# A change to a kernel

A Trainium2 kernel in raw Bass. Each change is traced through the code before it is run; then its result is given, and at the end why.

## The inputs

The reference program's inputs, by name, type and shape:

~~~text
x: float32 [4, 256, 256]
itok_BxS_13_99985: int32 [4, 256]
ctx_2048: float32 [4, 256, 256]
L0_attn_Wq: float32 [256, 256]
L0_attn_Wk: float32 [256, 256]
L0_attn_Wv: float32 [256, 256]
L0_attn_Wb: float32 [256, 16]
L0_attn_bb: float32 [16]
L0_attn_Wo: float32 [256, 256]
L0_ffn_router_weight: float32 [16, 256]
L0_ffn_router_bias: float32 [16]
L0_ffn_gate_up_proj: float32 [16, 256, 512]
L0_ffn_gate_up_proj_bias: float32 [16, 512]
L0_ffn_down_proj: float32 [16, 256, 256]
L0_ffn_down_proj_bias: float32 [16, 256]
L1_attn_wqkv: float32 [768, 256]
L1_attn_wg: float32 [256, 256]
L1_attn_wo: float32 [256, 256]
L1_attn_gn_weight: float32 [4]
L1_attn_gn_bias: float32 [4]
L1_xattn_w: float32 [256]
L1_xattn_u: float32 [256]
L1_ffn_sim_matrix: float32 [256, 32]
L1_ffn_gates: float32 [32]
L1_ffn_w_q: float32 [32, 64, 256]
L1_ffn_w_k: float32 [32, 64, 256]
L1_ffn_w_v: float32 [32, 64, 256]
L1_ffn_o_weights: float32 [32, 64, 256]
~~~

## The kernel

This version passes the check below. Parts that the changes do not touch are left out, as marked.

~~~python
from contextlib import ExitStack
import numpy as np
import concourse.bass as bass
from concourse import mybir
from concourse.alu_op_type import AluOpType as ALU
ACT = mybir.ActivationFunctionType
F32 = mybir.dt.float32
BF16 = mybir.dt.bfloat16
F32R = mybir.dt.float32r
I32 = mybir.dt.int32
AX = mybir.AxisListType.X
P = 128
NB, T, C = 4, 256, 256
TB = T // P
CC = C // P
H, D = 16, 16
NP = H // 2
Q = 32
# ... lines 19 to 24 left out
class Link:
    def __init__(self, eng, sem, per, it):
        self.eng, self.sem, self.per, self.it, self.n = eng, sem, per, it, 0
    def __call__(self, ins, behind=0):
        self.n += 1
        ins.then_inc(self.sem, 1)
        self.eng.wait_ge(self.sem, self.it * self.per + self.n - behind)
    def wait(self):
        self.eng.wait_ge(self.sem, self.it * self.per + self.n)
    def close(self):
        assert self.n == self.per, ("links", self.n, self.per)
def apart(eng, passed):
    eng.sem_inc(passed, 1)
def deferred(eng, stage, norm):
    stage(0, False)
    with eng.Fori(1, NB) as b:
        stage(b, True)
    norm(NB - 1)
def constants():
# ... lines 44 to 73 left out
    out["average"] = np.kron(np.eye(2, dtype=f32), np.full((64, 64), 1.0 / 64, f32))
# ... lines 75 to 80 left out
def build(nc, io, consts, out, debug=None):
    with ExitStack() as ctx:
        def sb(name, shape, dt=F32):
            return ctx.enter_context(nc.sbuf_tensor(name, shape, dt))
        ps = ctx.enter_context(nc.psum_tensor("ps", [P, 8 * 512], F32))
        def bank(n, k=1):
            return ps[:, 512 * n:512 * (n + k)]
        g = {
            "ident": sb("ident", [P, P]), "neg_half": sb("neg_half", [P, 8]),
            "xn": sb("xn", [P, NB, TB, C]), "xt": sb("xt", [P, CC, NB * T]),
            "ct": sb("ct", [P, NB, CC, T]),
        }
        g["passed"] = ctx.enter_context(nc.semaphore("passed"))
        g["ready"] = ctx.enter_context(nc.semaphore("ready"))
        g["norm_sems"] = [ctx.enter_context(nc.semaphore(f"norm_{n}")) for n in ("var_s", "rstd_s", "ys_s", "turn_s", "xt_s", "link_s")]
        def layer(run, stage):
            run(nc, io, consts, bank, g, out)
            if debug != stage or stage == "all":
                return True
            with nc.semaphore("finish") as finish, nc.Block() as block:
                @block.sync
                def _(sp):
                    sp.dma_start(out.rearrange("b (t p) c -> p b t c", p=P), g["xn"][:]).then_inc(finish, 16)
# ... lines 104 to 107 left out
        with ExitStack() as early:
# ... lines 109 to 111 left out
            with ExitStack() as later:
# ... lines 113 to 116 left out
                for run, stage in ((layer1_retention, "attn1"), (layer1_recurrence, "wkv"), (layer1_mixed_experts, "all")):
                    if not layer(run, stage):
# ... lines 119 to 122 left out
    def sem(name):
        return ctx.enter_context(nc.semaphore(f"{tag}_{name}"))
# ... lines 125 to 130 left out
def layer0_attention_in(nc, io, consts, bank, g, sb, sem, dram):
    ident, xn, xt, neg_half = (g[n] for n in ("ident", "xn", "xt", "neg_half"))
# ... lines 133 to 195 left out
    HG = H // NG
# ... lines 197 to 200 left out
    norm = Norm(nc, g, sb, bank(6), 0)
# ... lines 202 to 208 left out
    with nc.Block() as block:
        def run(**stages):
# ... lines 211 to 214 left out
            def beside_solve(i, stage, third):
                for name, *at in stage:
# ... lines 217 to 248 left out
            for stage in BESIDE_SOLVE[:SCORED]:
                beside_solve(0, stage, True)
# ... lines 251 to 366 left out
        def _(dve):
# ... lines 368 to 371 left out
            plink, flink, blink = (Link(dve, link, per, 0) for link, per in (
                (project_link, PROJECT_LINKS), (front_link, FRONT_LINKS), (back_link, BACK_LINKS)))
            def project(i, n):
                if n == 0:
                    if plink.n:
                        plink.close()
# ... lines 378 to 404 left out
            def turn(i, n):
                if n == 0:
                    if flink.n:
                        flink.close()
# ... lines 409 to 426 left out
            def residual(b, c):
                if c == 0:
                    if blink.n:
                        blink.close()
# ... lines 431 to 434 left out
                for gr in range(NG):
# ... lines 436 to 438 left out
                    gn = gain[rows, 1 - t, hs].rearrange("p (h a) -> p h a", a=1).broadcast_to([Q, HG, D])
                    blink(nc.vector.tensor_tensor(rhs[rows, hs, :], src, gn, ALU.mult))
                    nc.vector.tensor_tensor(rhs[rows, hs, :], rhs[rows, hs, :], v[rows, t, hs, :], ALU.add).then_inc(rhs_s, 1)
            def weigh(i):
# ... lines 443 to 445 left out
                flink(nc.vector.reciprocal(gtmp[:], gtmp[:]))
# ... lines 447 to 484 left out
            def outputs(b, n):
                if n == 1:
                    dve.wait_ge(ot_psum, b + 1)
                    ot = bank(6, 2).rearrange("p (t h d) -> p t h d", t=TB, h=H)
                    blink(nc.vector.reciprocal(rden[:], ot[:, :, :, D]))
# ... lines 490 to 498 left out
            plink.close()
            flink.close()
            blink.close()
# ... lines 502 to 694 left out
class Norm:
    def __init__(self, nc, g, sb, out_bank, before, links_before=None):
        self.nc, self.bank = nc, out_bank
        self.xn, self.xt, self.ident, self.neg_half, self.passed = (g[n] for n in ("xn", "xt", "ident", "neg_half", "passed"))
        self.y, self.ys = sb("y", [P, TB, C]), sb("ys", [P, TB, C])
        self.stats, self.mv, self.rstd = sb("stats", [P, TB, 6]), sb("mv", [P, TB, 2]), sb("rstd", [P, TB])
        self.var_s, self.rstd_s, self.ys_s, self.turn_s, self.xt_s, self.link_s = g["norm_sems"]
        self.before = NB * before
# ... lines 703 to 722 left out
def norm_measure(norm, dve, b):
    nc = norm.nc
    link = Link(dve, norm.link_s, 3, norm.links_before + b)
    for t in range(TB):
        st = nc.vector.bn_stats(norm.stats[:, t, :], norm.y[:, t, :])
    link(st)
# ... lines 729 to 731 left out
    link(ag)
# ... lines 733 to 740 left out
def norm_keep(norm, dve, b):
    dve.wait_ge(norm.ys_s, b + (norm.before + 1))
    apart(dve, norm.passed)
    norm.nc.vector.tensor_copy(norm.xn[:, b], norm.ys[:]).then_inc(norm.link_s, 1)
    dve.wait_ge(norm.link_s, (b + (norm.links_before + 1)) * 3)
# ... lines 746 to 748 left out
def layer0_experts_by_token_in(nc, io, bank, g, sb, sem, dram):
    E, VOCAB = NB, 12500
    SHARE = VOCAB // E
    ident, xn, xt, ct = (g[n] for n in ("ident", "xn", "xt", "ct"))
# ... lines 753 to 759 left out
    norm = Norm(nc, g, sb, bank(6), 1)
    ctx_in, ids_in, ct_psum, ct_s, mask_s = (sem(n) for n in ("ctx_in", "ids_in", "ct_psum", "ct_s", "mask_s"))
    z_psum, z_s, sz_s, hid_s, y_psum, y_s = (sem(n) for n in ("z_psum", "z_s", "sz_s", "hid_s", "y_psum", "y_s"))
    with nc.Block() as block:
# ... lines 764 to 769 left out
        def _(act):
# ... lines 771 to 773 left out
            def stage(b, before):
                for e in range(E):
                    act.wait_ge(z_s, b * E + e + 1 + E)
                    nc.scalar.activation(sz[:, e], z[:, e], ACT.Silu).then_inc(sz_s, 1)
                    if before and e == E - 1:
                        norm.scalar(act, b - 1)
            deferred(act, stage, lambda b: norm.scalar(act, b))
        @block.vector
        def _(dve):
# ... lines 783 to 794 left out
            dve.sem_inc(y_s, 1)
            def stage(b, before):
                def keep(e):
                    dve.wait_ge(z_psum, b * E + e + 1)
                    m = mask[:, e:e + 1, bass.ds(b * T, T)].broadcast_to([P, 2, T])
                    nc.vector.tensor_tensor(z[:, e].rearrange("p (f t) -> p f t", f=2), bank(e).rearrange("p (f t) -> p f t", f=2),
                                            m, ALU.mult).then_inc(z_s, 1)
                def gate(e):
                    dve.wait_ge(sz_s, b * E + e + 1)
                    dve.wait_ge(y_psum, b + 1)
                    nc.vector.tensor_tensor(hid[:, e].rearrange("p f t -> p (f t)"), sz[:, e], z[:, e], ALU.mult).then_inc(hid_s, 1)
                if before:
                    norm_measure(norm, dve, b - 1)
                keep(0)
                if before:
                    norm_scale(norm, dve, b - 1)
                for e in range(1, E):
                    keep(e)
                    gate(e - 1)
                    if before and e == 1:
                        norm_keep(norm, dve, b - 1)
                gate(E - 1)
                dve.wait_ge(y_psum, b + 2)
                y2 = bank(4, 2).rearrange("p (t c) -> p t c", t=TB)[:, :, 0:C]
                nc.vector.tensor_tensor(norm.y[:], y2, xn[:, b], ALU.add).then_inc(y_s, 1)
                dve.wait_ge(y_s, b + 2)
            deferred(dve, stage, lambda b: norm.vector(dve, b))
# ... lines 822 to 826 left out
        def _(pe):
# ... lines 828 to 835 left out
            def stage(b, before):
                for e in range(E):
                    pe.wait_ge(z_s, b * E + e + 1)
                    for f in range(2):
                        for k in range(CC):
                            mm = nc.tensor.matmul(bank(e)[:, f * T:f * T + T], ct[:, e, k, f * P:f * P + P], xt[:, k, bass.ds(b * T, T)],
                                                  start=(k == 0), stop=(k == CC - 1))
                    mm.then_inc(z_psum, 1)
                if before:
                    norm.tensor(pe, b - 1)
                pe.wait_ge(y_s, b + 1)
                for e in range(E):
                    pe.wait_ge(hid_s, b * E + e + 1)
                    for t in range(TB):
                        for f in range(2):
                            mm = nc.tensor.matmul(bank(4 + t)[:, 0:C], hid[:, e, f, t * P:t * P + P], ct[:, e, f, :],
                                                  start=(e == 0 and f == 0), stop=(e == E - 1 and f == 1))
                mm.then_inc(y_psum, 1)
            deferred(pe, stage, lambda b: norm.tensor(pe, b))
# ... lines 855 to 876 left out
def layer0_experts_by_router_in(nc, io, consts, bank, g, sb, sem, dram):
# ... lines 878 to 880 left out
    ident, xn, xt, neg_half, passed = (g[n] for n in ("ident", "xn", "xt", "neg_half", "passed"))
# ... lines 882 to 897 left out
    norm = Norm(nc, g, sb, bank(6), 2)
    stats, mv, rstd = sb("norm_stats", [P, NT, 6]), sb("norm_mv", [P, NT, 2]), sb("norm_rstd", [P, NT])
    rt_psum, rt_s, lg_psum, score_s, st_psum, st_s, bd_psum = (
        sem(n) for n in ("rt_psum", "rt_s", "lg_psum", "score_s", "st_psum", "st_s", "bd_psum"))
    gate_psum, up_psum, gate_s, sig_s, gs_s, up_s, hid_s, down_psum, acc_s = (
        sem(n) for n in ("gate_psum", "up_psum", "gate_s", "sig_s", "gs_s", "up_s", "hid_s", "down_psum", "acc_s"))
    route_s, stage_s, link_s = sem("route_s"), sem("stage_s"), sem("link_s")
    x_high_s, x_rest_s, w_high_s, w_rest_s, hid_high_s, hid_rest_s = (
        sem(n) for n in ("x_high_s", "x_rest_s", "w_high_s", "w_rest_s", "hid_high_s", "hid_rest_s"))
# ... lines 907 to 921 left out
    with nc.Block() as block:
# ... lines 923 to 971 left out
        def _(dve):
# ... lines 973 to 1001 left out
            route(nc.vector.reciprocal(count[:], count[:]))
# ... lines 1003 to 1006 left out
            def stage(x, e):
                if type(x) is not int or x:
                    dve.wait_ge(acc_s, x * 4)
                apart(dve, passed)
                nc.vector.tensor_copy(score2[:, e:e + 1], score[:, bass.ds(x, 1), :])
                nc.vector.tensor_copy(bias2[:, e:e + 1], gubt[:, bass.ds(x, 1), :]).then_inc(stage_s, 1)
                dve.wait_ge(stage_s, x * 2 + 1)
                nc.vector.tensor_scalar(bias2[:, e, 2:4], bias2[:, e, 2:4], 1.0, None, ALU.add).then_inc(stage_s, 1)
            stage(0, 0)
            def expert(x, e, first, last):
# ... lines 1017 to 1057 left out
                if first:
                    dve.wait_ge(bd_psum, 1)
                    nc.vector.tensor_tensor(acc[:].rearrange("p b t c -> p (b t c)"), bank(4, 4),
                                            xn[:].rearrange("p b t c -> p (b t c)"), ALU.add).then_inc(acc_s, 4)
# ... lines 1062 to 1064 left out
                if not last:
                    stage(x + 1, 1 - e)
# ... lines 1067 to 1075 left out
            link = Link(dve, link_s, 2, 0)
# ... lines 1077 to 1079 left out
            link(st)
            for n in range(NT):
                ag = nc.vector.bn_aggr(mv[:, n], stats[:, n])
            link(ag)
            nc.vector.tensor_scalar(rstd[:], mv[:, :, 1], LN_EPS, None, ALU.add).then_inc(norm.var_s, NB)
            dve.wait_ge(norm.rstd_s, norm.before + NB)
            for b in range(NB):
                for t in range(TB):
                    n = TB * b + t
                    sc = nc.vector.tensor_scalar(xn[:, b, t], acc[:, b, t], mv[:, n, 0:1], rstd[:, n:n + 1], ALU.subtract, ALU.mult)
# ... lines 1090 to 1108 left out
        def _(pe):
# ... lines 1110 to 1136 left out
                def project(n):
                    half, w = n // 2, n % 2
                    part = slice(half * HT, half * HT + HT)
                    pe.wait_ge(up_s, x * UNITS + n + 1)
                    for kind, done in ((0, gate_psum), (1, up_psum)):
                        col = slice(kind * F + w * P, kind * F + w * P + P)
                        for k in range(CC):
                            for a, b in ((w_high, x_high), (w_high, x_rest), (w_rest, x_high)):
                                mm = nc.tensor.matmul(bank(2 * (n % 2) + kind), a[:, e, k, col], b[:, k, part],
                                                      start=(k == 0 and b is x_high and a is w_high),
                                                      stop=(k == CC - 1 and a is w_rest))
                        mm.then_inc(done, 1)
                def down(x, e, k):
                    if k == 0:
                        pe.wait_ge(w_rest_s, x * 3 + 3)
                    pe.wait_ge(acc_s, x * 4 + k + 1)
                    pe.wait_ge(hid_rest_s, x * UNITS + (4 if k < 2 else 6))
                    for t in (2 * k, 2 * k + 1):
                        for w in range(2):
                            for a, b in ((hid_high, w_high), (hid_high, w_rest), (hid_rest, w_high)):
                                mm = nc.tensor.matmul(bank(4 + k)[:, t % 2 * C:t % 2 * C + C], a[:, w, t * P:t * P + P],
                                                      b[:, e, 2, w * C:w * C + C], start=(w == 0 and a is hid_high and b is w_high),
                                                      stop=(w == 1 and a is hid_rest))
                    mm.then_inc(down_psum, 1)
                pe.wait_ge(w_rest_s, x * 3 + 2)
                project(0)
                if not first:
                    for k in range(4):
                        down(x - 1, 1 - e, k)
                for n in range(1, UNITS):
                    project(n)
                    if first and n == 1:
                        biases()
                if last:
                    for k in range(4):
                        down(x, e, k)
            each_expert(pe, expert)
            for b in range(NB):
                pe.wait_ge(norm.ys_s, norm.before + b + 1)
                for c in range(CC):
                    for t in range(TB):
                        mm = nc.tensor.transpose(bank(4 + b)[:, c * T + t * P:c * T + t * P + P], xn[:, b, t, c * P:c * P + P], ident[:])
                mm.then_inc(norm.turn_s, 1)
def retention_inputs(io, consts, sb, sem, dram):
    RH, RD = 4, 64
    n = {
        "w_nat": sb("w_nat", [P, 10, C]),
        "xpos": sb("xpos", [P, TB, 2, 2, RD // 2]),
        "decay": sb("decay", [P, RH, 3 * P]),
        "average": sb("average", [P, P]),
        "gnw": sb("gnw", [P, 2]), "gnb": sb("gnb", [P, 2]), "c_in": sem("c_in"),
    }
    def load(sp):
        c_in = n["c_in"]
        for rows, name in ((slice(0, 6), "L1_attn_wqkv"), (slice(6, 8), "L1_attn_wg"), (slice(8, 10), "L1_attn_wo")):
            sp.dma_start(n["w_nat"][:, rows], io[name].rearrange("(n p) c -> p n c", p=P)).then_inc(c_in, 16)
        for name in ("xpos", "decay", "average"):
            sp.dma_start(n[name][:], consts[name]).then_inc(c_in, 16)
        for dst, name in (("gnw", "L1_attn_gn_weight"), ("gnb", "L1_attn_gn_bias")):
            for half in range(2):
                src = io[name].rearrange("(a k two) -> a two k", a=1, two=2)[:, half, :]
                sp.dma_start(n[dst][RD * half:RD * half + RD, :], src.broadcast_to([RD, 2]), allow_slow_non_contiguous=True).then_inc(c_in, 16)
    return n, load
def layer1_retention(nc, io, consts, bank, g, out):
    with ExitStack() as ctx:
        layer1_retention_in(nc, io, consts, bank, g, *tools(nc, ctx, "l1r"))
def layer1_retention_in(nc, io, consts, bank, g, sb, sem, dram):
    RH, RD = 4, 64
    ROT = RD // 2
    ident, xn, xt, neg_half, passed = (g[n] for n in ("ident", "xn", "xt", "neg_half", "passed"))
    w_nat, xpos, decay, average, gnw, gnb, c_in = (g["retention"][0][n] for n in ("w_nat", "xpos", "decay", "average", "gnw", "gnb", "c_in"))
    w_t = sb("w_t", [P, 10, CC, P])
    xs_t = sb("xs_t", [P, CC, T])
    qk = sb("qk", [P, TB, 2, RH, RD])
    rot = sb("rot", [P, TB, 2, RH, ROT])
    v = sb("v", [P, TB, RH, RD])
    qk_t = sb("qk_t", [P, 2, 2, T])
    s_t = sb("s_t", [P, RH, 3 * P])
    st6, mom, tot = sb("st6", [P, 2, 6]), sb("mom", [P, 2, 2]), sb("tot", [P, 2, 2])
    msq, vr, aw, ab = (sb(n, [P, 2]) for n in ("msq", "vr", "aw", "ab"))
# ... lines 1217 to 1229 stand in the diff
            stage(b, True, True)
        stage(NB - 1, True, False)
        norm(NB - 1)
    with nc.Block() as block:
        @block.sync
        def _(sp):
            g["mixed"][1](sp)
        @block.scalar
        def _(act):
            for n in range(5):
                act.wait_ge(wt_psum, n + 1)
                nc.scalar.copy(w_t[:, 2 * n:2 * n + 2].rearrange("p n k c -> p (n k c)"), bank(n)).then_inc(wt_s, 1)
            nc.scalar.copy(xs_t[:], xt[:, :, 0:T]).then_inc(xs_s, 1)
            def stage(b, before, after):
                for t in range(TB):
                    act.wait_ge(qkv_psum, b * TB + t + 1)
                    src = bank(2 * t, 2)[:, 0:3 * C].rearrange("p (h x d) -> p x h d", h=RH, x=3)
                    nc.scalar.copy(v[:, t], src[:, 2])
                    nc.scalar.copy(qk[:, t, :, :, ROT:RD], src[:, 0:2, :, ROT:RD]).then_inc(v_s, 1)
                act.wait_ge(gmin_s, b + 1)
                nc.scalar.activation(ge[:], gd[:], ACT.Exp).then_inc(gexp_s, 1)
                act.wait_ge(qkt_psum, b + 1)
                nc.scalar.copy(qk_t[:].rearrange("p x k t -> p (x k t)"), bank(5, 2)).then_inc(qkt_s, 1)
                if after:
                    act.wait_ge(g_psum, b + 1)
                    apart(act, passed)
                    nc.scalar.copy(xs_t[:], xt[:, :, bass.ds((b + 1) * T, T)]).then_inc(xs_s, 1)
                if before:
                    norm.scalar(act, b - 1)
            staged(act, stage, lambda b: norm.scalar(act, b))
# ... lines 1260 to 1267 stand in the diff
                    for x in range(2):
                        tab = xpos[:, t, x:x + 1]
                        nc.vector.tensor_tensor(qk[:, t, x, :, 0:ROT], src[:, x], tab[:, :, 0, :].broadcast_to([P, RH, ROT]), ALU.mult)
                        pair = src[:, x].rearrange("p h (n two) -> p h n two", two=2)
                        dst = rot[:, t, x].rearrange("p h (n two) -> p h n two", two=2)
                        sin = tab[:, :, 1, :].rearrange("p a (n two) -> p a n two", two=2)
                        for one in range(2):
                            mul = nc.vector.tensor_tensor(dst[:, :, :, one], pair[:, :, :, 1 - one],
                                                          sin[:, :, :, one].broadcast_to([P, RH, ROT // 2]), ALU.mult)
# ... lines 1277 to 1282 stand in the diff
                nc.vector.tensor_scalar(gd[:], bank(4), 20.0, None, ALU.min).then_inc(gmin_s, 1)
                if before:
                    norm_scale(norm, dve, b - 1)
                for h in range(RH):
                    dve.wait_ge(sc_psum, b * RH + h + 1)
                    nc.vector.tensor_tensor(s_t[:, h], bank(h)[:, 0:3 * P], decay[:, h], ALU.mult).then_inc(st_s, 1)
                if before:
                    norm_keep(norm, dve, b - 1)
# ... lines 1291 to 1299 stand in the diff
                link(bs)
                apart(dve, norm.passed)
                for k in range(2):
                    ag = nc.vector.bn_aggr(mom[:, k], st6[:, k])
# ... lines 1304 to 1314 stand in the diff
                link(nc.vector.tensor_tensor(ab[:], gnb[:], ab[:], ALU.subtract))
                for k in range(2):
                    ts = nc.vector.tensor_scalar(ret[:, k], bank(5)[:, k * T:k * T + T], aw[:, k:k + 1], ab[:, k:k + 1], ALU.mult, ALU.add)
# ... lines 1318 to 1326 stand in the diff
        def _(pool):
            def stage(b, before, after):
                if before:
                    norm.gpsimd(pool, b - 1)
                pool.wait_ge(gvar_s, b + 1)
                nc.gpsimd.tensor_tensor(vr[:], vr[:], neg_half[:, 0:2], ALU.pow).then_inc(gstd_s, 1)
            staged(pool, stage, lambda b: norm.gpsimd(pool, b))
        @block.tensor
        def _(pe):
            pe.wait_ge(c_in, 16 * 10)
            for n in range(10):
                for k in range(CC):
                    mm = nc.tensor.transpose(bank(n // 2)[:, (n % 2) * C + k * P:(n % 2) * C + k * P + P], w_nat[:, n, k * P:k * P + P], ident[:])
                if n % 2:
                    mm.then_inc(wt_psum, 1)
            pe.wait_ge(wt_s, 5)
            def project(b):
                pe.wait_ge(xs_s, b + 1)
                for t in range(TB):
                    for n0, n1 in ((0, 4), (4, 6)):
                        for k in range(CC):
                            mm = nc.tensor.matmul(bank(2 * t, 2)[:, n0 * P:n1 * P], xs_t[:, k, t * P:t * P + P], w_t[:, n0:n1, k, :],
                                                  start=(k == 0), stop=(k == CC - 1))
                    mm.then_inc(qkv_psum, 1)
            project(0)
            def stage(b, before, after):
                for n in range(2):
# ... lines 1354 to 1359 stand in the diff
                        for t in range(TB):
                            mm = nc.tensor.transpose(bank(5 + x)[:, k * T + t * P:k * T + t * P + P],
                                                     qk[:, t, x, 2 * k:2 * k + 2, :].rearrange("p h d -> p (h d)"), ident[:])
                mm.then_inc(qkt_psum, 1)
                pe.wait_ge(qkt_s, b + 1)
                for h in range(RH):
                    rows, k = slice(RD * (h % 2), RD * (h % 2) + RD), h // 2
                    nc.tensor.matmul(bank(h)[:, 0:T], qk_t[rows, 1, k, 0:P], qk_t[rows, 0, k, :], start=True, stop=True)
                    mm = nc.tensor.matmul(bank(h)[:, T:T + P], qk_t[rows, 1, k, P:T], qk_t[rows, 0, k, P:T], start=True, stop=True)
                    mm.then_inc(sc_psum, 1)
                for h in range(RH):
                    pe.wait_ge(st_s, b * RH + h + 1)
                    rows, k = slice(RD * (h % 2), RD * (h % 2) + RD), h // 2
                    dst = bank(5)[rows, k * T:k * T + T]
                    nc.tensor.matmul(dst, v[:, 0, h, :], s_t[:, h, 0:T], start=True, stop=False, tile_position=(0, RD * (h % 2)))
# ... lines 1375 to 1386 stand in the diff
                        mm = nc.tensor.matmul(bank(5)[:, t * C:t * C + C], ret[:, k, t * P:t * P + P], w_t[:, 8:10, k, :], start=(k == 0), stop=(k == 1))
                mm.then_inc(y_psum, 1)
            staged(pe, stage, lambda b: norm.tensor(pe, b))
def layer1_recurrence(nc, io, consts, bank, g, out):
    with ExitStack() as ctx:
        layer1_recurrence_in(nc, io, bank, g, *tools(nc, ctx, "l1w"))
def layer1_recurrence_in(nc, io, bank, g, sb, sem, dram):
    START = -1.0e38
    ident, xn, xt, ct = (g[n] for n in ("ident", "xn", "xt", "ct"))
    w, u = sb("w", [P, CC]), sb("u", [P, CC])
    o1, p1, q1 = (sb(n, [P, CC, T + 1]) for n in ("o1", "p1", "q1"))
    uk, top = sb("uk", [P, CC, T]), sb("top", [P, CC, T])
    e4 = sb("e4", [P, 4, CC, T])
    pv, ev = sb("pv", [P, CC, T]), sb("ev", [P, CC, T])
    num, dnm = sb("num", [P, CC, T]), sb("dnm", [P, CC, T])
    y_t = sb("y_t", [P, CC, T])
    norm = Norm(nc, g, sb, bank(6), 4, 3)
    c_in, set_s, uk_s, o_s, exps_s, exp_s, ev_s, pv_s, yt_s, y_psum, link_s = (
        sem(n) for n in ("c_in", "set_s", "uk_s", "o_s", "exps_s", "exp_s", "ev_s", "pv_s", "yt_s", "y_psum", "link_s"))
    LINKS = 10
    with nc.Block() as block:
        @block.sync
        def _(sp):
            with nc.allow_non_contiguous_dma("two short vectors"):
                sp.dma_start(w[:], io["L1_xattn_w"].rearrange("(k p) -> p k", p=P)).then_inc(c_in, 16)
                sp.dma_start(u[:], io["L1_xattn_u"].rearrange("(k p) -> p k", p=P)).then_inc(c_in, 16)
        @block.scalar
        def _(act):
            def stage(b, before):
                act.wait_ge(exps_s, b + 1)
                nc.scalar.activation(e4[:].rearrange("p n k t -> p (n k t)"), e4[:].rearrange("p n k t -> p (n k t)"), ACT.Exp).then_inc(exp_s, 1)
                if before:
                    norm.scalar(act, b - 1)
            deferred(act, stage, lambda b: norm.scalar(act, b))
        @block.vector
        def _(dve):
            nc.vector.memset(o1[:, :, 0:1], START).then_inc(set_s, 1)
            nc.vector.memset(p1[:, :, 0:1], 0.0).then_inc(set_s, 1)
            nc.vector.memset(q1[:, :, 0:1], 0.0).then_inc(set_s, 1)
            dve.wait_ge(set_s, 3)
            dve.wait_ge(c_in, 32)
            dve.sem_inc(yt_s, 1)
            def stage(b, before):
                link = Link(dve, link_s, LINKS, b)
                if before:
                    norm_measure(norm, dve, b - 1)
                kt = xt[:, :, bass.ds(b * T, T)]
                vt = ct[:, b]
                prior = o1[:, :, 0:T]
                for k in range(CC):
                    sc = nc.vector.tensor_tensor_scan(o1[:, k, 1:T + 1], w[:, k:k + 1].broadcast_to([P, T]), kt[:, k, :], START, ALU.add, ALU.max)
                link(sc)
                dve.wait_ge(uk_s, b + 1)
                link(nc.vector.tensor_tensor(top[:], prior, uk[:], ALU.max))
                nc.vector.tensor_tensor(e4[:, 0], prior, top[:], ALU.subtract)
                nc.vector.tensor_tensor(e4[:, 1], uk[:], top[:], ALU.subtract)
                for k in range(CC):
                    nc.vector.scalar_tensor_tensor(out=e4[:, 2, k], in0=o1[:, k, 0:T], scalar=w[:, k:k + 1], in1=o1[:, k, 1:T + 1],
                                                   op0=ALU.add, op1=ALU.subtract)
                nc.vector.tensor_tensor(e4[:, 3], kt, o1[:, :, 1:T + 1], ALU.subtract).then_inc(exps_s, 1)
                if before:
                    norm_scale(norm, dve, b - 1)
                    norm_keep(norm, dve, b - 1)
                dve.wait_ge(exp_s, b + 1)
                for k in range(CC):
                    sc = nc.vector.tensor_tensor_scan(q1[:, k, 1:T + 1], e4[:, 2, k], e4[:, 3, k], 0.0, ALU.mult, ALU.add)
                link(sc)
                link(nc.vector.tensor_tensor(dnm[:], e4[:, 0], q1[:, :, 0:T], ALU.mult))
                link(nc.vector.tensor_tensor(dnm[:], dnm[:], e4[:, 1], ALU.add))
                link(nc.vector.reciprocal(dnm[:], dnm[:]))
                dve.wait_ge(pv_s, b + 1)
                for k in range(CC):
                    sc = nc.vector.tensor_tensor_scan(p1[:, k, 1:T + 1], e4[:, 2, k], pv[:, k], 0.0, ALU.mult, ALU.add)
                link(sc)
                link(nc.vector.tensor_tensor(num[:], e4[:, 0], p1[:, :, 0:T], ALU.mult))
                dve.wait_ge(ev_s, b + 1)
                link(nc.vector.tensor_tensor(num[:], num[:], ev[:], ALU.add))
                nc.vector.tensor_tensor(y_t[:], num[:], dnm[:], ALU.mult).then_inc(yt_s, 1)
                dve.wait_ge(y_psum, b + 1)
                dve.wait_ge(yt_s, b + 2)
                link(nc.vector.tensor_tensor(norm.y[:].rearrange("p t c -> p (t c)"), bank(0), xn[:, b].rearrange("p t c -> p (t c)"), ALU.add))
                link.close()
            deferred(dve, stage, lambda b: norm.vector(dve, b))
        @block.gpsimd
        def _(pool):
            pool.wait_ge(c_in, 32)
            def stage(b, before):
                pool.wait_ge(yt_s, b + 1)
                ub = u[:].rearrange("p (k a) -> p k a", a=1).broadcast_to([P, CC, T])
                nc.gpsimd.tensor_tensor(uk[:], xt[:, :, bass.ds(b * T, T)], ub, ALU.add).then_inc(uk_s, 1)
                if before:
                    norm.gpsimd(pool, b - 1)
                pool.wait_ge(exp_s, b + 1)
                nc.gpsimd.tensor_tensor(pv[:], e4[:, 3], ct[:, b], ALU.mult).then_inc(pv_s, 1)
                nc.gpsimd.tensor_tensor(ev[:], e4[:, 1], ct[:, b], ALU.mult).then_inc(ev_s, 1)
            deferred(pool, stage, lambda b: norm.gpsimd(pool, b))
        @block.tensor
        def _(pe):
            def stage(b, before):
                if before:
                    norm.tensor(pe, b - 1)
                pe.wait_ge(yt_s, b + 2)
                for t in range(TB):
                    for k in range(CC):
                        mm = nc.tensor.transpose(bank(0)[:, t * C + k * P:t * C + k * P + P], y_t[:, k, t * P:t * P + P], ident[:])
                mm.then_inc(y_psum, 1)
            deferred(pe, stage, lambda b: norm.tensor(pe, b))
# ... lines 1494 to 1512 left out
def layer1_mixed_experts_in(nc, io, consts, bank, g, out, sb, sem, dram):
# ... lines 1514 to 1517 left out
    ident, xn, xt, neg_half = (g[n] for n in ("ident", "xn", "xt", "neg_half"))
# ... lines 1519 to 1534 left out
        sem(n) for n in ("mean_s", "aff_psum", "sq_s", "rn_s", "ex_s", "exx_s", "r_s", "rt_psum", "rt_s",
                         "rp_psum", "mix_s"))
    sum_psum, sum_s, m_psum, m_s, y_psum, var_s, rstd_s, fin_s, out_s, chain = (
        sem(n) for n in ("sum_psum", "sum_s", "m_psum", "m_s", "y_psum", "var_s", "rstd_s", "fin_s", "out_s", "chain"))
    with nc.Block() as block:
# ... lines 1540 to 1558 left out
        def _(dve):
# ... lines 1560 to 1593 left out
            step(nc.vector.reciprocal(one[:, 3:4], one[:, 2:3]))
# ... lines 1595 to 1605 left out
            for b in range(NB):
                dve.wait_ge(y_psum, b + 1)
                step(nc.vector.tensor_tensor(y[:, b].rearrange("p t c -> p (t c)"), bank(b), xn[:, b].rearrange("p t c -> p (t c)"), ALU.add))
# ... lines 1609 to 1680 left out
~~~

## The check

Each version is built for the chip and then run in the instruction-level simulator with its race detector on. The run must end, and the outputs must be finite and agree with the reference within bounds. A version can fail by a data race, a semaphore race, a deadlock, NaN or inf, wrong values, a read of memory that it has not written, or a refusal by the build. The simulator fills memory that was never written with NaN and refuses most reads of bytes that still belong to an earlier tile.

## Change 1, to the kernel above

~~~diff
--- before.py
+++ after.py
@@ -1217,13 +1217,13 @@
     ge, gn, gd = (sb(n, [P, 2 * T]) for n in ("ge", "gn", "gd"))
     ret = sb("ret", [P, 2, T])
     norm = Norm(nc, g, sb, bank(7), 3, 2)
-    wt_psum, wt_s = sem("wt_psum"), sem("wt_s")
+    wt_psum, wt_s, rot_link, y_s = sem("wt_psum"), sem("wt_s"), sem("rot_link"), sem("y_s")
     xs_s, qkv_psum, g_psum, v_s, rot_s, qkt_psum, qkt_s = (
         sem(n) for n in ("xs_s", "qkv_psum", "g_psum", "v_s", "rot_s", "qkt_psum", "qkt_s"))
     sc_psum, st_s, ret_psum, mom_s, tot_psum, gvar_s, gstd_s, gmin_s, gexp_s, ym_s, y_psum, link_s = (
         sem(n) for n in ("sc_psum", "st_s", "ret_psum", "mom_s", "tot_psum", "gvar_s", "gstd_s", "gmin_s", "gexp_s", "ym_s",
                          "y_psum", "link_s"))
-    LINKS = 17
+    LINKS = 14
     def staged(eng, stage, norm):
         stage(0, False, True)
         with eng.Fori(1, NB - 1) as b:
@@ -1260,8 +1260,8 @@
         @block.vector
         def _(dve):
             dve.wait_ge(c_in, 16 * 10)
-            def stage(b, before, after):
-                link = Link(dve, link_s, LINKS, b)
+            def rotate(b):
+                link = Link(dve, rot_link, 2, b)
                 for t in range(TB):
                     dve.wait_ge(v_s, b * TB + t + 1)
                     src = bank(2 * t, 2)[:, 0:3 * C].rearrange("p (h x d) -> p x h d", h=RH, x=3)[:, 0:2, :, 0:ROT]
@@ -1277,6 +1277,10 @@
                     link(mul)
                     add = nc.vector.tensor_tensor(qk[:, t, :, :, 0:ROT], qk[:, t, :, :, 0:ROT], rot[:, t], ALU.add)
                 add.then_inc(rot_s, 1)
+                link.close()
+            rotate(0)
+            def stage(b, before, after):
+                link = Link(dve, link_s, LINKS, b)
                 if before:
                     norm_measure(norm, dve, b - 1)
                 dve.wait_ge(g_psum, b + 1)
@@ -1291,9 +1295,6 @@
                 dve.wait_ge(gexp_s, b + 1)
                 link(nc.vector.scalar_tensor_tensor(out=gn[:], in0=ge[:], scalar=2.0, in1=ge[:], op0=ALU.add, op1=ALU.mult))
                 link(nc.vector.tensor_scalar(gd[:], gn[:], 2.0, None, ALU.add))
-                link(nc.vector.reciprocal(ge[:], gd[:]))
-                link(nc.vector.tensor_tensor(gn[:], gn[:], ge[:], ALU.mult))
-                link(nc.vector.tensor_tensor(gn[:], gn[:], bank(4), ALU.mult))
                 dve.wait_ge(ret_psum, b + 1)
                 for k in range(2):
                     bs = nc.vector.bn_stats(st6[:, k], bank(5)[:, k * T:k * T + T])
@@ -1304,11 +1305,14 @@
                 link(ag)
                 link(nc.vector.tensor_tensor(msq[:], mom[:, :, 0], mom[:, :, 0], ALU.mult))
                 nc.vector.tensor_tensor(mom[:, :, 1], mom[:, :, 1], msq[:], ALU.add).then_inc(mom_s, 1)
+                link(nc.vector.reciprocal(ge[:], gd[:]))
                 dve.wait_ge(tot_psum, b + 1)
                 link(nc.vector.tensor_copy(tot[:].rearrange("p k m -> p (k m)"), bank(6)[:, 0:4]))
                 link(nc.vector.tensor_tensor(msq[:], tot[:, :, 0], tot[:, :, 0], ALU.mult))
                 nc.vector.scalar_tensor_tensor(out=vr[:], in0=tot[:, :, 1], scalar=LN_EPS, in1=msq[:], op0=ALU.add,
                                                op1=ALU.subtract).then_inc(gvar_s, 1)
+                link(nc.vector.tensor_tensor(gn[:], gn[:], ge[:], ALU.mult))
+                link(nc.vector.tensor_tensor(gn[:], gn[:], bank(4), ALU.mult))
                 dve.wait_ge(gstd_s, b + 1)
                 link(nc.vector.tensor_tensor(aw[:], vr[:], gnw[:], ALU.mult))
                 link(nc.vector.tensor_tensor(ab[:], tot[:, :, 0], aw[:], ALU.mult))
@@ -1318,9 +1322,12 @@
                 link(ts)
                 nc.vector.tensor_tensor(ret[:].rearrange("p k t -> p (k t)"), ret[:].rearrange("p k t -> p (k t)"), gn[:],
                                         ALU.mult).then_inc(ym_s, 1)
+                if after:
+                    rotate(b + 1)
                 dve.wait_ge(y_psum, b + 1)
                 y2 = bank(5).rearrange("p (t c) -> p t c", t=TB)
-                link(nc.vector.tensor_tensor(norm.y[:], y2, xn[:, b], ALU.add))
+                nc.vector.tensor_tensor(norm.y[:], y2, xn[:, b], ALU.add).then_inc(y_s, 1)
+                dve.wait_ge(y_s, b + 1)
                 link.close()
             staged(dve, stage, lambda b: norm.vector(dve, b))
         @block.gpsimd
@@ -1354,6 +1361,8 @@
                     for k in range(CC):
                         mm = nc.tensor.matmul(bank(4)[:, n * T:n * T + T], w_t[:, 6 + n, k, :], xs_t[:, k, :], start=(k == 0), stop=(k == CC - 1))
                 mm.then_inc(g_psum, 1)
+                if before:
+                    pe.wait_ge(y_s, b)
                 pe.wait_ge(rot_s, b + 1)
                 for x in range(2):
                     for k in range(2):
@@ -1375,12 +1384,12 @@
                     mm = nc.tensor.matmul(dst[:, P:T], v[:, 1, h, :], s_t[:, h, T:T + P], start=False, stop=True,
                                           tile_position=(0, RD * (h % 2)))
                 mm.then_inc(ret_psum, 1)
+                pe.wait_ge(mom_s, b + 1)
+                nc.tensor.matmul(bank(6)[:, 0:4], average[:], mom[:].rearrange("p k m -> p (k m)"), start=True, stop=True).then_inc(tot_psum, 1)
                 if after:
                     project(b + 1)
                 if before:
                     norm.tensor(pe, b - 1)
-                pe.wait_ge(mom_s, b + 1)
-                nc.tensor.matmul(bank(6)[:, 0:4], average[:], mom[:].rearrange("p k m -> p (k m)"), start=True, stop=True).then_inc(tot_psum, 1)
                 pe.wait_ge(ym_s, b + 1)
                 for t in range(TB):
                     for k in range(2):
~~~

### Trace

1. Hunks in order.
   - Semaphores `rot_link` and `y_s` are added, and `LINKS` goes from 17 to 14.
   - The head of the DVE `stage` becomes `rotate(b)`, with its own `Link(dve, rot_link, 2, b)`. It reads banks 0-3 and writes `qk` and `rot`.
   - `rotate` gains a close, a call `rotate(0)` precedes the stages, and `stage` opens its own `Link`.
   - Three links leave the place after `gd`: the reciprocal into `ge`, `gn*ge`, and `gn*bank(4)`.
   - The reciprocal reappears after the `mom_s` increment, and the two multiplies after the `gvar_s` increment.
   - `rotate(b + 1)` is called after `ym_s`. The `norm.y` write increments `y_s`, followed by a DVE wait on it.
   - PE gains `pe.wait_ge(y_s, b)` before the transposes into banks 5-6.
   - The PE `average` matmul into bank 6 moves ahead of `project(b + 1)` and `norm.tensor`.

2. Link counts. Before: 2 (`mul`, t=0,1), 5 (`gn`, `gd`, reciprocal, two multiplies), then bs, ag, msq, tot, msq, aw, ab, ab, ts, y make 10. The sum is 17.
   After, in `stage`: gn, gd, bs, ag, msq, reciprocal, tot, msq, gn, gn, aw, ab, ab, ts. That is 14, so `link.close()` holds. `rotate` makes 2 against `per` 2.
   Values: `rotate(0)` waits 1, 2; `rotate(1)`, called in stage 0, waits 3, 4; inside the loop b=1,2 give `rotate(2)` and `rotate(3)`, ending at 8. The stage link runs 1-14, 15-28, 29-42, 43-56. Each semaphore is incremented by DVE alone.

3. Trips of `staged`: `stage(0, False, True)`, b=1 and 2 with both flags, then b=3 with `after` False. Rotations 0, 1, 2, 3 each occur once, so `rot_s` reaches 1..4 and the PE wait `rot_s >= b + 1` is met in all four stages.

4. Can DVE, waiting in `rotate(b + 1)` during stage b, block its own supplier? It needs `v_s >= (b+1)*TB + t + 1`. ACT provides this at the head of its stage b+1, after finishing stage b.
   - ACT stage b needs `gmin_s`, `qkt_psum` and `g_psum`, all given earlier in stage b, then `norm.scalar(act, b - 1)`.
   - The `Norm` engine bodies are left out. The DVE parts for b-1 (`norm_measure`, `norm_scale`, `norm_keep`) all precede `rotate(b + 1)`, and the pool part heads the pool stage.
   - `qkv_psum` comes from `project(b + 1)`, after PE passes `mom_s >= b + 1`, which DVE incremented before this point, and after `xs_s >= b + 2`, which ACT sends before `norm.scalar`.
   - `norm.tensor(pe, b - 1)` follows `project`, and PE reaches it without `ym_s`.
   No edge returns to DVE's later work. In stage 0 `rotate(0)` depends only on `project(0)` and ACT's copies, both free of DVE.

5. Does the moved `average` matmul close a circle? PE waits `mom_s >= b + 1` before projecting. DVE reaches the `mom_s` increment after `ret_psum`, which PE issued just above, and after `gexp_s`, which ACT gives before its xs copy. Nothing there wants the projection. DVE's next need, `tot_psum`, now arrives sooner.

6. Does `rotate(b + 1)` overwrite `qk` that PE still reads? The transposes of `qk` for b sit ahead of `project(b + 1)` on PE. The Trainium skill's TensorE page says matmuls start and complete in program order, so `qkv_psum` for b+1 implies those reads ended. ACT waits on it, `v_s` follows, and DVE waits on `v_s`. The same chain protects `v` from ACT's new copy, because the retention matmuls are also ahead of the projection. ACT writes `ROT:RD` and DVE `0:ROT`, which are disjoint.

7. Banks 0-3. `project(b + 1)` overwrites scores that DVE read into `s_t`; PE waited on `st_s` for every h, so they are free. The score matmuls of stage b+1 come after `rot_s >= b + 2` (DVE reads done) and `qkt_s` (ACT reads done, as ACT's copies of `v` precede its `qk_t` copy). During rotation t=0 uses banks 0-1 and t=1 banks 2-3; DVE follows ACT through `v_s` and ACT follows PE through `qkv_psum`, so two engines never share a bank there.

8. Bank 5 is the delicate place. Formerly `rot_s` of stage b+1 came after the `norm.y` add, so it ordered the transposes behind that read. Now `rot_s` for b+1 fires before the add that reads `bank(5)`. Can the transposes of stage b+1 land on y of stage b? In stage c PE runs `pe.wait_ge(y_s, c)` when `before`; stage 1 waits for 1, which the stage-0 add provides. Stage 3 waits for 3, from stage 2. `before` is False only in stage 0, where there is no prior add. The line stands ahead of the transposes, and the read is complete when `y_s` counts. Bank 6's earlier read, `tot`, was linked well before.

9. Bank 4 is now read later, by `gn*bank(4)`. The next writer is the g matmul of stage b+1, issued before the new `y_s` wait. It sits behind `pe.wait_ge(ym_s, b + 1)` in stage b, and `ym_s` increments after the `bank(4)` link has been waited on. That order holds without `y_s`. `project` and `norm.tensor` use banks 0-3 and 7, and the `average` matmul bank 6, so none meets the later bank-4 read.

10. Bank 6 for the moved matmul: ACT's copy of `bank(5, 2)` was waited through `qkt_s`, and `norm` owns `bank(7)`. Its place ahead of `project` changes no operand: `average` was loaded before, `mom` is signalled.

11. DVE hazards of the moved arithmetic. The reciprocal reads `gd` after its link and writes `ge`, last read by the linked `gn` op. `gn*ge` follows the reciprocal's link; `gn*bank(4)` follows that. While pool raises `vr` to a power, DVE touches only `gn`, `ge` and bank 4. `aw` still reads `vr` after `gstd_s`. ACT's next Exp into `ge` needs `gmin_s` of stage b+1, far behind. The `bank(4)` multiply has one PSUM input, and all operands start at partition 0.

12. `norm.y` lost its link but gained `dve.wait_ge(y_s, b + 1)`, so the next `norm_measure`, and the closing `norm.vector(dve, 3)`, read finished data. `y_s` becomes 1..4, matching both waits. `rot` is rewritten only after many waited links. `ret` and `gn` are rewritten after `y_psum`, which implies `ym_s`.

13. `apart(dve, norm.passed)` stays where it was after `link(bs)`. Why such increments are placed is not shown; no new instruction has a printed line that demands one. Semaphore growth is two.

14. No fault was found. The riskiest new access is the stage b+1 transposes into banks 5-6 against the `norm.y` read of `bank(5)`, closed by `pe.wait_ge(y_s, b)`. Next is the early `qk` rewrite, closed by `qkv_psum` through `v_s`. The remaining doubt lies in the unseen `Norm` bodies. The forecast is that the version passes.

Verdict before the run: it passes the check (chance of passing: 90 in 100).

### Result

The version passed the check.

## Why change 1 passed

A near version failed with a data race:

~~~text
PsumBankConflict: PSUM bank conflict (core 0): PE WRITE(ps) and the earlier DVE READ(ps) both use PSUM bank 5, partitions 0-31, and nothing orders them: the earlier instruction is DVE instruction #1560 and engine PE is only synchronized with DVE instructions through #1559.
Prior Instruction I-7486 : DVE TensorTensor wait:S[l1r_y_psum]>=1 out=[dt.float32@l1r_y_set:[[512, 128], [1, 512]]] in=[dt.float32@ps_set+2560:[[4096, 128], [1, 512]], dt.float32@xn_set:[[2048, 128], [1, 512]]] op=AluOpType.add  update:S[l1r_link_s]++1
[cut]
~~~

From that version to this one:

~~~diff
--- before.py
+++ after.py
@@ -1218,5 +1218,5 @@
     ret = sb("ret", [P, 2, T])
     norm = Norm(nc, g, sb, bank(7), 3, 2)
-    wt_psum, wt_s, rot_link = sem("wt_psum"), sem("wt_s"), sem("rot_link")
+    wt_psum, wt_s, rot_link, y_s = sem("wt_psum"), sem("wt_s"), sem("rot_link"), sem("y_s")
     xs_s, qkv_psum, g_psum, v_s, rot_s, qkt_psum, qkt_s = (
         sem(n) for n in ("xs_s", "qkv_psum", "g_psum", "v_s", "rot_s", "qkt_psum", "qkt_s"))
@@ -1224,5 +1224,5 @@
         sem(n) for n in ("sc_psum", "st_s", "ret_psum", "mom_s", "tot_psum", "gvar_s", "gstd_s", "gmin_s", "gexp_s", "ym_s",
                          "y_psum", "link_s"))
-    LINKS = 15
+    LINKS = 14
     def staged(eng, stage, norm):
         stage(0, False, True)
@@ -1327,5 +1327,6 @@
                 dve.wait_ge(y_psum, b + 1)
                 y2 = bank(5).rearrange("p (t c) -> p t c", t=TB)
-                link(nc.vector.tensor_tensor(norm.y[:], y2, xn[:, b], ALU.add))
+                nc.vector.tensor_tensor(norm.y[:], y2, xn[:, b], ALU.add).then_inc(y_s, 1)
+                dve.wait_ge(y_s, b + 1)
                 link.close()
             staged(dve, stage, lambda b: norm.vector(dve, b))
@@ -1361,4 +1362,6 @@
                         mm = nc.tensor.matmul(bank(4)[:, n * T:n * T + T], w_t[:, 6 + n, k, :], xs_t[:, k, :], start=(k == 0), stop=(k == CC - 1))
                 mm.then_inc(g_psum, 1)
+                if before:
+                    pe.wait_ge(y_s, b)
                 pe.wait_ge(rot_s, b + 1)
                 for x in range(2):
~~~

The change could most easily have broken at bank 5. In the kernel before it, DVE finished the `norm.y` add for stage b, which reads `bank(5)`, before it reached the rotation of stage b+1, so PE's `pe.wait_ge(rot_s, b + 1)` also placed the next transposes behind that read. With `rotate(b + 1)` called before the add, `rot_s` no longer says anything about it.

The replacement is `.then_inc(y_s, 1)` on the add and `pe.wait_ge(y_s, b)` ahead of the transposes into `bank(5 + x)`. PE waits for 1, 2 and 3 in stages 1 to 3; stage 0 has no earlier add.

The near version had the add on `l1r_link_s`, which PE never waits on. Its message names that add, DVE #1560 with `l1r_y_psum` at 1, so stage 0's. PE was synchronized only through #1559, likely the rotation's last add, which increments `rot_s`. The PE write is likely the first transpose of stage 1; the message does not identify it. Apart from the declaration of `y_s`, `LINKS` going from 15 to 14, and `dve.wait_ge(y_s, b + 1)` taking over the wait that `link` made on DVE, these two `y_s` lines (the second under `if before:`) are what separate the failing version from this one.

The deciding rule, that two engines' accesses to one PSUM bank and quadrant need an order, is in the message and in the Trainium skill's PSUM page.

The trace in hindsight. Step 8 decided it: it saw that `rot_s` for b+1 now fires before the add that reads `bank(5)`, and closed that with `pe.wait_ge(y_s, c)`, the line whose absence failed in the near version. The counts hold on recount: 17 links before, 14 now, 2 in `rotate`, and `y_s` reaching 4 with PE waiting for 1 to 3. Step 4 rested partly on the left-out `Norm` bodies, as did step 12's closing `norm.vector(dve, 3)`. The run settles, for the simulator, that no deadlock arises through them, and that step 13's unexplained `apart` placement raised no failure. Behaviour on a chip: not run.

To carry over. When work that signals another engine is moved ahead of a PSUM read in the same loop, check whether that signal had also been ordering the other engine's next write to the bank behind the read. If it had, find what now does so, for instance a semaphore incremented by the read, as `y_s` is here, and waited on by the writer.
